# A change to a kernel

A Trainium2 kernel in raw Bass. Each change is traced through the code before it is run; then its result is given, and at the end why.

## The inputs

From the reference program:

~~~python
kernel_name = 'mk_adaln_attn_ffn_d1_seqx_r4_7dde50'
~~~

The reference program's inputs, by name, type and shape:

~~~text
x: float32 [4, 512, 512]
fside_BxSxS_0: float32 [4, 512, 512]
cond_512: float32 [4, 128]
L0_cond_w: float32 [512]
L0_cond_u: float32 [512]
L0_attn_Wq: float32 [512, 2048]
L0_attn_bq: float32 [2048]
L0_attn_Wk: float32 [512, 2048]
L0_attn_bk: float32 [2048]
L0_attn_Wv: float32 [512, 2048]
L0_attn_bv: float32 [2048]
L0_attn_Wo: float32 [2048, 512]
L0_attn_bo: float32 [512]
L0_cond2_w: float32 [512]
L0_cond2_u: float32 [512]
L0_ffn_gate_w: float32 [512, 32]
L0_ffn_w_gate: float32 [32, 512, 352]
L0_ffn_w_up: float32 [32, 512, 352]
L0_ffn_w_down: float32 [32, 352, 512]
L0_ffn_sw_gate: float32 [512, 704]
L0_ffn_sw_up: float32 [512, 704]
L0_ffn_sw_down: float32 [704, 512]
~~~

## The kernel

This version passes the check below. Parts that the changes do not touch are left out, as marked.

~~~python
import numpy as np
import concourse.bass as bass
from concourse import mybir
from contextlib import ExitStack
F32 = mybir.dt.float32
F32R = mybir.dt.float32r
BF16 = mybir.dt.bfloat16
I32 = mybir.dt.int32
U32 = mybir.dt.uint32
ALU = mybir.AluOpType
ACT = mybir.ActivationFunctionType
AX = mybir.AxisListType
P = 128
B, S, C = 4, 512, 512
KC = C // P
TC = S // P
T = B * S
NT = T // P
H, D = 16, 128
HG = 4
NG = H // HG
TD = 128
E, M = 32, 352
SH = 2 * M
NGRP, GSEL, TOPK = 4, 2, 6
EPG = E // NGRP
MCH = [(0, 128), (128, 128), (256, 96)]
SCH = [(128 * i, min(128, SH - 128 * i)) for i in range(-(-SH // P))]
NBLK = (T * TOPK + E * P - 1) // P
NBLK_ROOM = NBLK + 3
SCALE = 1.0 / float(np.sqrt(np.float32(D)))
NEG = -1.0e30
V_BQ, V_BK, V_BV, V_W1, V_W2, V_U1, V_U2, V_BO, V_N = 0, 16, 32, 48, 52, 56, 60, 64, 68
CREDIT = 2
def done(n):
    return n + (1 + CREDIT)
def pipeline(eng, total, unroll, depth, step):
    ahead = -(-depth // unroll) * unroll
    def peeled(n):
        def tile(k):
            m = n - k
            return (m, m % 2, m // 2, m % unroll) if 0 <= m < total else None
        return tile
    def looped(i, u):
        def tile(k):
            m = u - k
            return unroll * i + m, m % 2, (unroll // 2) * i + m // 2, m % unroll
        return tile
    for n in range(ahead):
        step(peeled(n))
    with eng.Fori(ahead // unroll, total // unroll) as i:
        for u in range(unroll):
            step(looped(i, u))
    for n in range(total // unroll * unroll, total + depth):
        step(peeled(n))
def chunk(tensor, n):
    return tensor[:].rearrange("p b k s -> p (b k) s")[:, bass.ds(n, 1), :].rearrange("p o s -> p (o s)")
def first_gate(nc, keep, x, fs, cond, w1, u1, bq, bk, bv, bo, w2, u2):
    ident, cols, bqs, par1, par2, one = (keep[k] for k in ("ident", "cols", "bqs", "par1", "par2", "one"))
    ch, cl, x1 = keep["ch"], keep["cl"], keep["x1"]
    with ExitStack() as ctx:
        sb = lambda n, s, d=F32: ctx.enter_context(nc.sbuf_tensor(n, s, d))
        sem = lambda n: ctx.enter_context(nc.semaphore(n))
        two = lambda n: sb(n, [P, 2, S])
        kin, xin = sb("kin0", [P, KC, TC, P]), sb("xin0", [P, KC, TC, P])
        rows = sb("rows", [V_N, P])
        te = sb("te", [P, B, TD])
        small = sb("small", [P, 64])
        kt, ek, eu, ekv, dl, dk = (two(f"g0_{n}") for n in ("kt", "ek", "eu", "ekv", "dl", "dk"))
        nf, nb, df, db = (two(f"g0_{n}") for n in ("nf", "nb", "df", "db"))
        ps = lambda n, w=S: ctx.enter_context(nc.psum_tensor(n, [P, w], F32))
        psk = [ps(f"psk{i}") for i in range(2)]
        psx = [ps(f"psx{i}") for i in range(KC)]
        dec, psv = ps("decay0_ps", KC), ps("psv", V_N)
        v_in, te_in = sem("v_in"), sem("te_in")
        k_in, x_in = [sem("k_in_first"), sem("k_in_rest")], sem("x_in")
        ident_steps, cols_done = sem("ident_steps"), sem("cols_done")
        t_chain, s_chain = sem("time_steps"), sem("decay_steps")
        k_T, x_T, kt_done, min_done, exp_done = (sem(n) for n in ("k_T", "x_T", "kt0_done", "min0_done", "exp0_done"))
        products_done, scan_done, sums_done = sem("products0_done"), sem("scan0_done"), sem("sums0_done")
        factor_steps, c_steps, hi_done = (sem(n) for n in ("factor0_steps", "c0_steps", "c0_hi"))
        block = ctx.enter_context(nc.Block())
        vec = [(V_BQ, bq, 16), (V_BK, bk, 16), (V_BV, bv, 16), (V_W1, w1, 4), (V_W2, w2, 4), (V_U1, u1, 4),
               (V_U2, u2, 4), (V_BO, bo, 4)]
        column = lambda v, i: v[0, :, i * P:(i + 1) * P].rearrange("(t p) c -> p t c", p=P)
        @block.sync
        def _(sp):
            sp.dma_start(te[:], cond.partition_broadcast(P)).then_inc(te_in, 16)
            for at, v, n in vec:
                sp.dma_start(rows[at:at + n, :], v.rearrange("(r p) -> r p", p=P)).then_inc(v_in, 16)
            for i in range(KC):
                sp.dma_start(xin[:, i, :, :], column(x, i)).then_inc(x_in, 16)
        @block.gpsimd
        def _(pool):
            nc.gpsimd.memset(ident[:], 0.0).then_inc(ident_steps, 1)
            pool.wait_ge(ident_steps, 1)
            nc.gpsimd.affine_select(out=ident[:], in_=ident[:], compare_op=ALU.not_equal, fill=1.0, base=0,
                                    pattern=[[-1, P]], channel_multiplier=1).then_inc(ident_steps, 1)
            tt = nc.gpsimd.tensor_tensor
            def products(n):
                p = n % 2
                pool.wait_ge(exp_done, n + 1)
                if n >= 2:
                    pool.wait_ge(scan_done, n - 1)
                    pool.wait_ge(sums_done, 2 * (n - 1))
                tt(ekv[:, p, :], ek[:, p, :], kt[:, p, :], ALU.mult).then_inc(products_done, 1)
                tt(dl[:, p, :], eu[:, p, :], ek[:, p, :], ALU.subtract).then_inc(products_done, 1)
                pool.wait_ge(products_done, 3 * n + 2)
                tt(dk[:, p, :], dl[:, p, :], kt[:, p, :], ALU.mult).then_inc(products_done, 1)
            def sums(n):
                p = n % 2
                pool.wait_ge(scan_done, n + 1)
                tt(nb[:, p, :], nf[:, p, :], nb[:, p, :], ALU.add)
                tt(db[:, p, :], df[:, p, :], db[:, p, :], ALU.add).then_inc(sums_done, 1)
                pool.wait_ge(sums_done, 2 * n + 1)
                pool.wait_ge(products_done, 3 * n + 3)
                tt(nf[:, p, :], nb[:, p, :], dk[:, p, :], ALU.add)
                tt(df[:, p, :], db[:, p, :], dl[:, p, :], ALU.add).then_inc(sums_done, 1)
            products(0)
            for n in range(KC):
                if n + 1 < KC:
                    products(n + 1)
                sums(n)
        @block.tensor
        def _(pe):
            pe.wait_ge(ident_steps, 2)
            def keys(n):
                pe.wait_ge(k_in[min(n, 1)], 16 if n == 0 else 16 * (KC - 1))
                if n >= 2:
                    pe.wait_ge(kt_done, n - 1)
                for t in range(TC):
                    last = nc.tensor.transpose(psk[n % 2][:, t * P:(t + 1) * P], kin[:, n, t, :], ident[:])
                last.then_inc(k_T, 1)
            keys(0)
            pe.wait_ge(v_in, 16 * len(vec))
            nc.tensor.transpose(psv[:], rows[:], ident[0:V_N, 0:V_N]).then_inc(x_T, 1)
            for n in range(KC):
                if n + 1 < KC:
                    keys(n + 1)
                pe.wait_ge(x_in, 16 * KC)
                for t in range(TC):
                    last = nc.tensor.transpose(psx[n][:, t * P:(t + 1) * P], xin[:, n, t, :], ident[:])
                last.then_inc(x_T, 1)
        @block.scalar
        def _(act):
            for i in range(KC):
                act.dma_start(kin[:, i, :, :], column(fs, i)).then_inc(k_in[min(i, 1)], 16)
            def keys(n):
                act.wait_ge(k_T, n + 1)
                if n >= 2:
                    act.wait_ge(products_done, 3 * (n - 1))
                nc.scalar.activation(kt[:, n % 2, :], psk[n % 2][:], ACT.Copy).then_inc(kt_done, 1)
            def exponentials(n):
                p = n % 2
                act.wait_ge(min_done, n + 1)
                nc.scalar.activation(ek[:, p, :], ek[:, p, :], ACT.Exp)
                nc.scalar.activation(eu[:, p, :], eu[:, p, :], ACT.Exp).then_inc(exp_done, 1)
            def factor(n):
                act.wait_ge(x_T, n + 2)
                nc.scalar.activation(x1[:, n, :], psx[n][:], ACT.Copy)
                nc.scalar.activation(psx[n][:], psx[n][:], ACT.Exp, scale=-1.0).then_inc(factor_steps, 1)
                act.wait_ge(factor_steps, 2 * n + 1)
                nc.scalar.activation(psx[n][:], psx[n][:], ACT.Identity, bias=one[:]).then_inc(factor_steps, 1)
            act.wait_ge(x_T, 1)
            nc.scalar.activation(cols[:], psv[:], ACT.Copy).then_inc(cols_done, 1)
            act.wait_ge(cols_done, 1)
            nc.scalar.activation(small[:, 0:8], cols[:, V_W1:V_W1 + 8], ACT.Exp).then_inc(s_chain, 1)
            act.wait_ge(s_chain, 1)
            nc.scalar.activation(small[:, 8:16], small[:, 0:8], ACT.Exp, scale=-1.0).then_inc(s_chain, 1)
            keys(0)
            act.wait_ge(t_chain, 1)
            nc.scalar.activation(small[:, 20:24], small[:, 16:20], ACT.Exp, scale=-1.0).then_inc(s_chain, 1)
            exponentials(0)
            for n in range(KC):
                if n + 1 < KC:
                    keys(n + 1)
                    exponentials(n + 1)
                factor(n)
                if n >= 1:
                    act.wait_ge(c_steps, 3 * n)
                    nc.scalar.activation(ch[:, 0, n - 1, :], psx[n - 1][:], ACT.Copy).then_inc(hi_done, 1)
            act.wait_ge(c_steps, 3 * KC)
            nc.scalar.activation(ch[:, 0, KC - 1, :], psx[KC - 1][:], ACT.Copy).then_inc(hi_done, 1)
        @block.vector
        def _(dve):
            nc.vector.memset(one[:], 1.0)
            dve.wait_ge(te_in, 16)
            nc.vector.tensor_reduce(small[:, 16:20], te[:], AX.X, ALU.add).then_inc(t_chain, 1)
            dve.wait_ge(cols_done, 1)
            def minima(n):
                p = n % 2
                dve.wait_ge(kt_done, n + 1)
                if n >= 2:
                    dve.wait_ge(products_done, 3 * (n - 1))
                    dve.wait_ge(scan_done, n - 1)
                nc.vector.tensor_scalar(ek[:, p, :], kt[:, p, :], 30.0, None, ALU.min)
                nc.vector.tensor_scalar(eu[:, p, :], kt[:, p, :], cols[:, V_U1 + n:V_U1 + n + 1], 30.0, ALU.add,
                                        ALU.min).then_inc(min_done, 1)
            def low(n):
                dve.wait_ge(hi_done, n + 1)
                nc.vector.tensor_tensor(cl[:, 0, n, :], psx[n][:], ch[:, 0, n, :].bitcast(F32), ALU.subtract)
            def scans(n):
                p = n % 2
                dve.wait_ge(products_done, 3 * n + 1)
                if n >= 2:
                    dve.wait_ge(c_steps, 3 * (n - 1))
                col = dec[:, n:n + 1].broadcast_to([P, S])
                for f, b, src in ((nf, nb, ekv), (df, db, ek)):
                    nc.vector.tensor_tensor_scan(f[:, p, :], col, src[:, p, :], 0.0, ALU.mult, ALU.add)
                    last = nc.vector.tensor_tensor_scan(b[:, p, ::-1], col, src[:, p, ::-1], 0.0, ALU.mult, ALU.add)
                last.then_inc(scan_done, 1)
            def fraction(n):
                p = n % 2
                dve.wait_ge(sums_done, 2 * n + 2)
                dve.wait_ge(factor_steps, 2 * n + 2)
                nc.vector.scalar_tensor_tensor(out=df[:, p, :], in0=df[:, p, :], scalar=1e-8, in1=psx[n][:],
                                               op0=ALU.max, op1=ALU.mult).then_inc(c_steps, 1)
                dve.wait_ge(c_steps, 3 * n + 1)
                nc.vector.reciprocal(psx[n][:], df[:, p, :]).then_inc(c_steps, 1)
                dve.wait_ge(c_steps, 3 * n + 2)
                nc.vector.scalar_tensor_tensor(out=psx[n][:], in0=nf[:, p, :], scalar=par1[:, 0, n, 2:3], in1=psx[n][:],
                                               op0=ALU.mult, op1=ALU.mult).then_inc(c_steps, 1)
            minima(0)
            dve.wait_ge(s_chain, 3)
            nc.vector.tensor_scalar(small[:, 24:28], small[:, 20:24], 1.0, None, ALU.add).then_inc(t_chain, 1)
            dve.wait_ge(t_chain, 2)
            nc.vector.reciprocal(small[:, 28:32], small[:, 24:28]).then_inc(t_chain, 1)
            dve.wait_ge(t_chain, 3)
            nc.vector.tensor_scalar(small[:, 32:36], small[:, 28:32], 0.5, 0.5, ALU.mult, ALU.add)
            nc.vector.tensor_scalar(small[:, 36:40], small[:, 28:32], 0.2, 0.8, ALU.mult, ALU.add).then_inc(t_chain, 1)
            dve.wait_ge(t_chain, 4)
            for l, par in enumerate((par1, par2)):
                nc.vector.tensor_tensor(par[:, :, :, 0], small[:, 32:36].unsqueeze(2).broadcast_to([P, B, KC]),
                                        small[:, 8 + 4 * l:12 + 4 * l].unsqueeze(1).broadcast_to([P, B, KC]), ALU.mult)
                u_row = (V_U1, V_U2)[l]
                nc.vector.tensor_copy(par[:, :, :, 1], cols[:, u_row:u_row + KC].unsqueeze(1).broadcast_to([P, B, KC]))
                nc.vector.tensor_copy(par[:, :, :, 2], small[:, 36:40].unsqueeze(2).broadcast_to([P, B, KC]))
            nc.vector.tensor_scalar(bqs[:], cols[:, V_BQ:V_BQ + H], SCALE, None, ALU.mult).then_inc(t_chain, 1)
            dve.wait_ge(t_chain, 5)
            nc.vector.tensor_copy(dec[:], par1[:, 0, :, 0]).then_inc(t_chain, 1)
            dve.wait_ge(t_chain, 6)
            for n in range(KC):
                if n + 1 < KC:
                    minima(n + 1)
                scans(n)
                if n >= 1:
                    fraction(n - 1)
                if n >= 2:
                    low(n - 2)
            fraction(KC - 1)
            low(KC - 2)
            low(KC - 1)
S_BANKS = ((0, 2), (3,), (1,))
P_AT = [0, 128, 384, 768]
P_N = 1280
T_BANKS = ((0,), (1, 3), (2,))
T_AT = {0: 0, 1: 512, 3: 896, 2: 1024}
TURNS = {"a": (0, 1), "b": (2,)}
NIT = B * NG
NQ = NIT - NG
NFIRST = (B - 2) * NG
PE_START = "Xk".split()
ACT_START = "u u u u u u u u u u u u u u u u gk ge".split()
DVE_START = "gm".split()
POOL_START = "u u u u u u u u u u u u u u u u p1 p2 p3".split()
SP_START = "u u u u u u u u u u u u u u u u Nx U U U U".split()
AHEAD = 4
PE_ORDER = "S0 V0 V1 V2 a0 Xx S1 b0 V3 Q0 K2 A0 a1 Q1 b1 S2 K3 A1 Q2 S3 a2 k0 b2 Q3 A2 Xk a3 k1 b3 P0 A3 P1 R0 R1 O2 O3".split()
ACT_ORDER = "u u u E0 V0 u N0 V1 V2 a0 gx E1 V3 r2 u r3 u b0 N1 K2 Q0 u a1 A0 u u gc u Q1 b1 E2 u K3 N2 A1 u u Q2 a2 E3 b2 k0 N3 Q3 A2 a3 gk u b3 u k1 A3 h0 ge u h1".split()
DVE_ORDER = "M0 ga i0 V0 gb V1 V2 a0 M1 i1 V3 gd gr b0 gR gf K2 a1 M2 A0 b1 ha i2 K3 hb A1 M3 a2 i3 b2 k0 A2 a3 b3 gm k1 A3 O0 hd O1 hr hR hf O2 O3".split()
POOL_ORDER = "u u u s1 u u u r2 r3 u u u u u cl u s2 u u u h0 p2 p1 u h1 p3".split()
SP_ORDER = "f Nk o z0 u u u Nx Tx u u z1 u s0 u u s1 u u z2 u sc lc s2 u U s3 z3 lq U U U".split()
UNITS = "O3 O2 K2 O1 K3 Q1 v0 k0 v1 Q2 O0 Q3 k1 v3 q0 v2".split()
RING = 4
def unit_of(it, w):
    kind, at = w[0].upper(), it if w[0].isupper() else it + 1
    there = -NG <= at < NQ if kind == "Q" else 0 <= at < NIT
    return (kind, int(w[1]), at) if there else None
def weight_stream():
    return [u for it in range(-NG - 1, NIT) for u in (unit_of(it, w) for w in UNITS) if u]
def projections():
    seq = []
    for it in range(-NG - 1, NIT):
        for e in PE_START if it < -NG else PE_ORDER:
            kind, h = e[0], e[1]
            if kind == "Q" and it < NQ:
                seq.append(("Q", HG * (it + NG) + int(h)))
            elif kind in "VK" and it >= 0:
                seq.append((kind, HG * it + int(h)))
            elif kind == "k" and 0 <= it + 1 < NIT:
                seq.append(("K", HG * (it + 1) + int(h)))
            elif (kind == "P" or e in ("O2", "O3")) and it >= 0:
                seq.append(("O", HG * it + int(h)))
            elif e == "Xx" and it < NFIRST:
                seq.append(("x", it + NG))
            elif e == "Xk" and it + 1 < NIT:
                seq.append(("k", it + 1 + NG))
    return seq
def split_products(nc, out, highs_lows, start, stop):
    terms = [(a, b) for (ah, al), (bh, bl) in highs_lows for a, b in ((ah, bh), (ah, bl), (al, bh))]
    for i, (a, b) in enumerate(terms):
        last = nc.tensor.matmul(out, a, b, start=start and i == 0, stop=stop and i == len(terms) - 1)
    return last
def attention(nc, keep, dr, x, fs, wq, wk, wv, wo):
    ident, cols, bqs, par1, par2, one = (keep[k] for k in ("ident", "cols", "bqs", "par1", "par2", "one"))
    ch, cl, x1 = keep["ch"], keep["cl"], keep["x1"]
    with ExitStack() as ctx:
        sb = lambda n, s, d=F32: ctx.enter_context(nc.sbuf_tensor(n, s, d))
        sem = lambda n: ctx.enter_context(nc.semaphore(n))
        ps = lambda n: ctx.enter_context(nc.psum_tensor(n, [P, S], F32))
        ring = sb("w_ring", [P, RING, S])
        qk_w = {w: (sb(f"w{w}_high", [P, n, KC, P], F32R), sb(f"w{w}_low", [P, n, KC, P], F32R)) for w, n in (("Q", 1), ("K", 2))}
        vo_w = {w: (sb(f"w{w}_high", [P, KC, HG * D], F32R), sb(f"w{w}_low", [P, KC, HG * D], F32R)) for w in "VO"}
        kin, xin = sb("k_rows", [P, TC, P]), sb("x_rows", [P, TC, P])
        qo, qraw = sb("q_out", [P, S]), sb("q_raw", [P, H, P])
        qh, ql = sb("q_high", [P, 2, S], F32R), sb("q_low", [P, 2, S], F32R)
        kh, kl = sb("k_high", [P, 2, S], F32R), sb("k_low", [P, 2, S], F32R)
        xst, chst, clst = sb("x_stage", [P, S]), sb("c_high_stage", [P, S], F32R), sb("c_low_stage", [P, S], F32R)
        vh, vl = sb("v_high", [P, TC, HG * D], F32R), sb("v_low", [P, TC, HG * D], F32R)
        prob = sb("prob", [P, 2, P_N])
        pth, ptl = sb("pT_high", [P, P_N], F32R), sb("pT_low", [P, P_N], F32R)
        oth, otl = sb("oT_high", [P, HG, S], F32R), sb("oT_low", [P, HG, S], F32R)
        nmax, rsum, rinv = sb("neg_max", [P, 2, TC]), sb("row_sum", [P, 2, TC]), sb("row_inv", [P, 2, TC])
        identb, maskb = sb("ident_b", [P, P], BF16), sb("mask_b", [P, P], BF16)
        zero = sb("zero_row", [P, C])
        kt, ek, ekv, dl1, dk1, dl2, dk2 = (sb(f"g_{n}", [P, S]) for n in ("kt", "ek", "ekv", "dl1", "dk1", "dl2", "dk2"))
        nf, nb, df, db, ex = (sb(f"g_{n}", [P, S]) for n in ("nf", "nb", "df", "db", "ex"))
        pj = [ps("proj0"), ps("proj1")]
        pss = [ps(f"scores{i}") for i in range(3)]
        pst = [ps("weights_T0"), ps("weights_T1")]
        psa = ps("average_T")
        u_in, u_hi, u_lo = [sem(f"unit_in{i}") for i in range(RING)], sem("unit_high"), sem("unit_low")
        q_in, q_out, q_hi, q_lo = sem("q_raw_in"), sem("q_stored"), sem("q_high_done"), sem("q_low_done")
        xt_out, c_out, c_in, acc_in = sem("xT_stored"), sem("c_stored"), sem("c_loaded"), sem("x1_loaded")
        k_in, x_in, f_out, x1_out = sem("k_rows_in"), sem("x_rows_in"), sem("f2_stored"), sem("x1_stored")
        consts, filled = sem("consts_done"), sem("slots_filled")
        mm = {w: sem(f"{w}_mm") for w in "QKVO"}
        q_left = sem("q_left")
        hi = {w: sem(f"{w}_high_done") for w in "KV"}
        ev = {w: sem(f"{w}_left") for w in "KVO"}
        k_T, x_T, kt_done, factor = sem("k_T"), sem("x_T"), sem("kt_done"), sem("factor_steps")
        s_mm, s_max, s_exp, s_rec, s_norm = (sem(n) for n in ("scores_mm", "max_done", "exp_done", "rinv_done", "norm_done"))
        t_mm, t_hi, t_lo = sem("pT_mm"), sem("pT_high_done"), sem("pT_low_done")
        a_mm, a_hi, a_lo = sem("avg_mm"), sem("oT_high_done"), sem("oT_low_done")
        min_done, ge_done = sem("min_done"), sem("gate_exp_done")
        ekv_done, extra1_steps, extra2_steps = sem("ekv_done"), sem("extra1_steps"), sem("extra2_steps")
        scan1, sums1_steps, inverse1, c_done, c_hi, c_lo = (
            sem(n) for n in ("scan1", "sums1_steps", "inverse1_steps", "c_done", "c_hi", "c_lo"))
        scan2, sums2_steps, inverse2, f_done = (sem(n) for n in ("scan2", "sums2_steps", "inverse2_steps", "f_done"))
        block = ctx.enter_context(nc.Block())
        FILLS = (NIT + NG) * 4
        FILL = NBLK_ROOM * P // FILLS
        FP = 104
        TQ = S // H
        assert FILL * FILLS == NBLK_ROOM * P and FILL % FP == 0
        stream = weight_stream()
        unit_at = {u: i for i, u in enumerate(stream)}
        seq = projections()
        seq_at = {u: i for i, u in enumerate(seq)}
        bank = lambda kind, n: pj[seq_at[kind, n] % 2]
        decay = lambda layer, b, i: (par1, par2)[layer][:, b, i, 0:1].broadcast_to([P, S])
        gate_batch = lambda it: (it // NG + 2) % B
        def w_source(w, h, it):
            g = it % NG
            at = (g * HG + h) * D
            if w in "QK":
                return (wq if w == "Q" else wk)[:, at:at + D].rearrange("(k p) m -> p k m", p=P)
            if w == "V":
                return wv[h * P:(h + 1) * P, g * HG * D:(g + 1) * HG * D]
            return wo[at:at + D, :]
        def w_split(w, h, it, part):
            if w in "QK":
                return qk_w[w][part][:, h % 2 if w == "K" else 0, :, :].rearrange("p k m -> p (k m)")
            return vo_w[w][part][:, h, :]
        def c_dest(it, part):
            return (chst, clst)[part][:] if it >= 0 else (ch, cl)[part][:, 1, it % KC, :]
        head = lambda t, n: t[:, n % 2, :].rearrange("p (t j) -> p t j", j=H)
        head_raw = lambda n: qraw[:, :, n % HG * TQ:(n % HG + 1) * TQ].rearrange("p j t -> p t j")
        def wait_after(eng, s, n):
            if n > 0:
                eng.wait_ge(s, n)
        @block.sync
        def _(sp):
            def load_unit(u):
                if u is None:
                    return
                i, (w, h, _) = unit_at[u], u
                wait_after(sp, u_lo, i - RING + 1)
                dst = ring[:, i % RING, :]
                if w in "QK":
                    dst = dst.rearrange("p (k m) -> p k m", k=KC)
                sp.dma_start(dst, w_source(*u)).then_inc(u_in[i % RING], 16)
            def load_k(it):
                if it < NIT:
                    wait_after(sp, k_T, it + NG)
                    i = it % KC
                    sp.dma_start(kin[:], fs[gate_batch(it), :, i * P:(i + 1) * P].rearrange("(t p) c -> p t c", p=P)).then_inc(k_in, 16)
            def load_x(it):
                if it < NFIRST:
                    wait_after(sp, x_T, it + NG)
                    i = it % KC
                    sp.dma_start(xin[:], x[gate_batch(it), :, i * P:(i + 1) * P].rearrange("(t p) c -> p t c", p=P)).then_inc(x_in, 16)
            def store_xT(it):
                if it < NFIRST:
                    i = it % KC
                    sp.wait_ge(factor, 2 * (it + NG) + 1)
                    sp.dma_start(dr["xT"][gate_batch(it), :, i * S:(i + 1) * S], xst[:]).then_inc(xt_out, 16)
            def store_c(it):
                if 0 <= it < NFIRST:
                    i, b = it % KC, gate_batch(it)
                    sp.wait_ge(c_lo, it + NG + 1)
                    for h, part in enumerate((chst, clst)):
                        sp.dma_start(dr["cT"][b, :, (h * KC + i) * S:(h * KC + i + 1) * S], part[:].bitcast(F32)).then_inc(c_out, 16)
            def load_c(it):
                if 0 <= it < NFIRST and it % NG == NG - 1:
                    b = gate_batch(it)
                    sp.wait_ge(c_out, 32 * KC * (b - 1))
                    sp.wait_ge(mm["K"], HG * NG * (b - 1))
                    sp.wait_ge(mm["V"], HG * NG * (b - 1))
                    for h, part in enumerate((ch, cl)):
                        sp.dma_start(part[:, b % 2, :, :].rearrange("p k s -> p (k s)").bitcast(F32),
                                     dr["cT"][b, :, h * KC * S:(h + 1) * KC * S]).then_inc(c_in, 16)
            def store_q(it, h):
                if it < NQ:
                    n = HG * (it + NG) + h
                    sp.wait_ge(q_left, n + 1)
                    j = n % H
                    sp.dma_start(dr["q"][n // H, :, :, P * j:P * (j + 1)].rearrange("g p m -> p g m"),
                                 qo[:].rearrange("p (g m) -> p g m", g=NG)).then_inc(q_out, 16)
            def load_q(it):
                if 0 <= it < NIT:
                    wait_after(sp, q_lo, HG * it)
                    if it % NG == 0:
                        sp.wait_ge(q_out, 16 * H * (it // NG + 1))
                    sp.dma_start(qraw[:].rearrange("p j t -> p (j t)"), dr["q"][it // NG, it % NG]).then_inc(q_in, 16)
            def store_f2(it):
                if it >= 0:
                    sp.wait_ge(f_done, it + 1)
                    sp.dma_start(dr["f2"][KC * gate_batch(it) + it % KC], nb[:]).then_inc(f_out, 16)
            def store_x1(b):
                sp.wait_ge(ev["O"], HG * NG * (b + 1))
                sp.dma_start(dr["x1"][b].rearrange("p (k s) -> p k s", k=KC), x1[:]).then_inc(x1_out, 16)
            def next_x1(it):
                if it % NG == 0 and it > 0:
                    b = it // NG
                    store_x1(b - 1)
                    sp.wait_ge(xt_out, 16 * KC * b)
                    sp.wait_ge(x1_out, 16 * b)
                    sp.dma_start(x1[:], dr["xT"][b].rearrange("p (k s) -> p k s", k=KC)).then_inc(acc_in, 16)
            sp.wait_ge(consts, 1)
            load_k(-NG)
            for it in range(-NG - 1, NIT):
                units, ahead = iter(UNITS if it < -NG else UNITS[AHEAD:]), iter(UNITS)
# ... lines 454 to 486 left out
        def _(pool):
            tt = nc.gpsimd.tensor_tensor
            def split_low(u):
                if u is None:
                    return
                i = unit_at[u]
                pool.wait_ge(u_hi, i + 1)
                tt(w_split(*u, 1), ring[:, i % RING, :], w_split(*u, 0).bitcast(F32), ALU.subtract).then_inc(u_lo, 1)
            def split_queries(n):
                pool.wait_ge(q_hi, n + 1)
                tt(head(ql, n), head_raw(n), head(qh, n).bitcast(F32), ALU.subtract).then_inc(q_lo, 1)
            def weighted_keys(j):
                pool.wait_ge(ge_done, j + 1)
                wait_after(pool, scan1, min(j, NFIRST + NG))
                wait_after(pool, scan2, j - NG)
                tt(ekv[:], ek[:], kt[:], ALU.mult).then_inc(ekv_done, 1)
            def extra(j, count, dl, dk, steps):
                pool.wait_ge(ge_done, j + 1)
                tt(dl[:], dl[:], ek[:], ALU.subtract).then_inc(steps, 1)
                pool.wait_ge(steps, 2 * count + 1)
                tt(dk[:], dl[:], kt[:], ALU.mult).then_inc(steps, 1)
            def sums(count, scan, steps, extra_steps, dl, dk):
                pool.wait_ge(scan, count + 1)
                tt(nb[:], nf[:], nb[:], ALU.add)
                tt(db[:], df[:], db[:], ALU.add).then_inc(steps, 1)
                pool.wait_ge(steps, 2 * count + 1)
                pool.wait_ge(extra_steps, 2 * count + 2)
                tt(nf[:], nb[:], dk[:], ALU.add)
                tt(df[:], db[:], dl[:], ALU.add).then_inc(steps, 1)
# ... lines 516 to 546 left out
        def _(pe):
            pe.wait_ge(consts, 5)
            def take_bank(kind, n):
                i = seq_at[kind, n]
                if i >= 2:
                    before, m = seq[i - 2]
                    if before in "KVO":
                        pe.wait_ge(ev[before], m + 1)
                    elif before == "Q":
                        pe.wait_ge(q_left, m + 1)
                    else:
                        pe.wait_ge(*((factor, 2 * m + 1) if before == "x" else (kt_done, m + 1)))
                return pj[i % 2]
            def project(w, n, b, u):
                pe.wait_ge(u_lo, unit_at[u] + 1)
                out = take_bank(w, n)
                wh, wl = qk_w[w]
                slot = n % 2 if w == "K" else 0
                split_products(nc, out[:], [((wh[:, slot, k, :], wl[:, slot, k, :]), (ch[:, b % 2, k, :], cl[:, b % 2, k, :]))
                                            for k in range(KC)], True, True).then_inc(mm[w], 1)
            def queries(it, h):
                b = it // NG + 1
                if b == 1:
                    pe.wait_ge(c_lo, KC)
                elif b > 1:
                    pe.wait_ge(c_in, 32 * (b - 1))
                project("Q", HG * (it + NG) + h, b, ("Q", h, it))
            def values(n):
                it, t = divmod(n, HG)
                b = it // NG
                pe.wait_ge(u_lo, max(unit_at["V", k, it] for k in range(KC)) + 1)
                out, ts = take_bank("V", n), slice(t * P, (t + 1) * P)
                wh, wl = vo_w["V"]
                split_products(nc, out[:], [((ch[:, b % 2, k, ts], cl[:, b % 2, k, ts]), (wh[:, k, :], wl[:, k, :]))
                                            for k in range(KC)], True, True).then_inc(mm["V"], 1)
# ... lines 582 to 597 left out
            def transposes(n, turns):
                pe.wait_ge(s_norm, n + 1)
                for x_ in turns:
                    turn = 3 * n + x_
                    wait_after(pe, t_lo, turn - 1)
                    at = 0
                    for j in T_BANKS[x_]:
                        for i in range(j, TC):
                            last = nc.tensor.transpose(pst[turn % 2][:, at:at + P],
                                                       prob[:, n % 2, P_AT[i] + j * P:P_AT[i] + (j + 1) * P], ident[:])
                            at += P
                    last.then_inc(t_mm, 1)
            def average(n):
                it, h = divmod(n, HG)
                pe.wait_ge(ev["V"], HG * it + HG)
                pe.wait_ge(t_lo, 3 * n + 3)
                wait_after(pe, a_lo, n)
                ds = slice(h * D, (h + 1) * D)
                for j in range(TC):
                    pt = slice(T_AT[j], T_AT[j] + (TC - j) * P)
                    last = split_products(nc, psa[:, j * P:], [((vh[:, j, ds], vl[:, j, ds]), (pth[:, pt], ptl[:, pt]))],
                                          j == 0, j == TC - 1)
                last.then_inc(a_mm, 1)
# ... lines 621 to 634 left out
            def gate_rows(kind, j):
                rows, loaded, left = (kin, k_in, k_T) if kind == "k" else (xin, x_in, x_T)
                pe.wait_ge(loaded, 16 * (j + 1))
                out = take_bank(kind, j)
                for t in range(TC):
                    last = nc.tensor.transpose(out[:, t * P:(t + 1) * P], rows[:, t, :], ident[:])
                last.then_inc(left, 1)
# ... lines 642 to 681 left out
        def _(act):
            def split_high(u):
                if u is None:
                    return
                i, (w, h, it) = unit_at[u], u
                act.wait_ge(u_in[i % RING], 16 * (i // RING + 1))
                if w == "Q":
                    wait_after(act, mm["Q"], HG * (it + NG) + h)
                elif w == "K":
                    wait_after(act, mm["K"], HG * it + h - 1)
                else:
                    wait_after(act, mm[w], HG * it)
                nc.scalar.activation(w_split(*u, 0), ring[:, i % RING, :], ACT.Copy).then_inc(u_hi, 1)
            def keys(n):
                g, h = (n // HG) % NG, n % HG
                act.wait_ge(mm["K"], n + 1)
                wait_after(act, s_mm, 3 * (n - 1))
                nc.scalar.activation(kh[:, h % 2, :], bank("K", n)[:], ACT.Identity,
                                     bias=cols[:, V_BK + g * HG + h:V_BK + g * HG + h + 1]).then_inc(hi["K"], 1)
            def queries(n):
                j = n % H
                act.wait_ge(mm["Q"], n + 1)
                wait_after(act, q_out, 16 * n)
                nc.scalar.activation(qo[:], bank("Q", n)[:], ACT.Identity, bias=bqs[:, j:j + 1], scale=SCALE).then_inc(q_left, 1)
            def split_queries(n):
                act.wait_ge(q_in, 16 * (n // HG + 1))
                wait_after(act, s_mm, 3 * (n - 1))
                nc.scalar.activation(head(qh, n), head_raw(n), ACT.Copy).then_inc(q_hi, 1)
            def values(n):
                it, t = divmod(n, HG)
                act.wait_ge(mm["V"], n + 1)
                wait_after(act, a_mm, HG * it)
                nc.scalar.activation(vh[:, t, :], bank("V", n)[:], ACT.Copy).then_inc(hi["V"], 1)
            def exponentials(n):
                wait_after(act, t_mm, 3 * (n - 1))
                for x_, tiles in enumerate(S_BANKS):
                    act.wait_ge(s_max, 3 * n + x_ + 1)
                    at = 0
                    for i in tiles:
                        w = (i + 1) * P
                        last = nc.scalar.activation(prob[:, n % 2, P_AT[i]:P_AT[i] + w], pss[x_][:, at:at + w], ACT.Exp,
                                                    bias=nmax[:, n % 2, i:i + 1], accum_out=rsum[:, n % 2, i:i + 1])
                        at += w
                    last.then_inc(s_exp, 1)
            def normalise(n):
                act.wait_ge(s_rec, n + 1)
                for i in range(TC):
                    w = prob[:, n % 2, P_AT[i]:P_AT[i] + (i + 1) * P]
                    last = nc.scalar.activation(w, w, ACT.Copy, scale=rinv[:, n % 2, i:i + 1])
                last.then_inc(s_norm, 1)
            def weights_T(n, turns):
                wait_after(act, a_mm, n)
                for x_ in turns:
                    tiles = T_BANKS[x_]
                    at, w = T_AT[tiles[0]], sum((TC - j) * P for j in tiles)
                    act.wait_ge(t_mm, 3 * n + x_ + 1)
                    nc.scalar.activation(pth[:, at:at + w], pst[(3 * n + x_) % 2][:, 0:w], ACT.Copy).then_inc(t_hi, 1)
            def averaged(n):
                it, h = divmod(n, HG)
                g = it % NG
                wait_after(act, mm["O"], HG * it)
                act.wait_ge(a_mm, n + 1)
                nc.scalar.activation(oth[:, h, :], psa[:], ACT.Identity,
                                     bias=cols[:, V_BV + g * HG + h:V_BV + g * HG + h + 1]).then_inc(a_hi, 1)
            def gate_keys(it):
                act.wait_ge(k_T, it + NG + 1)
                wait_after(act, ekv_done, it + NG)
                wait_after(act, extra1_steps, 2 * min(it + NG, NFIRST + NG))
                wait_after(act, extra2_steps, 2 * it)
                nc.scalar.activation(kt[:], bank("k", it + NG)[:], ACT.Copy).then_inc(kt_done, 1)
            def gate_exponentials(it):
                act.wait_ge(min_done, it + NG + 1)
                nc.scalar.activation(ek[:], ek[:], ACT.Exp)
                if it < NFIRST:
                    last = nc.scalar.activation(dl1[:], dl1[:], ACT.Exp)
                if it >= 0:
                    last = nc.scalar.activation(dl2[:], dl2[:], ACT.Exp)
                last.then_inc(ge_done, 1)
            def gate_factor(it):
                n, i = it + NG, it % KC
                act.wait_ge(x_T, n + 1)
                wait_after(act, xt_out, 16 * n)
                nc.scalar.activation(xst[:], bank("x", n)[:], ACT.Copy)
                wait_after(act, c_lo, n)
                nc.scalar.activation(ex[:], bank("x", n)[:], ACT.Exp, scale=-1.0).then_inc(factor, 1)
                act.wait_ge(factor, 2 * n + 1)
                nc.scalar.activation(ex[:], ex[:], ACT.Identity, bias=one[:]).then_inc(factor, 1)
            def gate_high(it):
                act.wait_ge(c_done, it + NG + 1)
                wait_after(act, c_out, 32 * it)
                nc.scalar.activation(c_dest(it, 0), ex[:], ACT.Copy).then_inc(c_hi, 1)
# ... lines 773 to 819 left out
            def keys(n):
                g, h = (n // HG) % NG, n % HG
                dve.wait_ge(hi["K"], n + 1)
                stt(out=kl[:, h % 2, :], in0=bank("K", n)[:], scalar=cols[:, V_BK + g * HG + h:V_BK + g * HG + h + 1],
                    in1=kh[:, h % 2, :].bitcast(F32), op0=ALU.add, op1=ALU.subtract).then_inc(ev["K"], 1)
            def values(n):
                t = n % HG
                dve.wait_ge(hi["V"], n + 1)
                tt(vl[:, t, :], bank("V", n)[:], vh[:, t, :].bitcast(F32), ALU.subtract).then_inc(ev["V"], 1)
            def output(n):
                it, t = divmod(n, HG)
                acc = x1[:, t, :]
                dve.wait_ge(mm["O"], n + 1)
                if it % NG:
                    dve.wait_ge(ev["O"], n - HG + 1)
                elif it:
                    dve.wait_ge(acc_in, 16 * (it // NG))
                tt(acc, bank("O", n)[:], acc, ALU.add).then_inc(ev["O"], 1)
            def maxima(n):
                wait_after(dve, s_exp, 3 * (n - 1))
                for x_, tiles in enumerate(S_BANKS):
                    dve.wait_ge(s_mm, 3 * n + x_ + 1)
                    at = 0
                    for i in tiles:
                        last = nc.vector.tensor_reduce(nmax[:, n % 2, i:i + 1], pss[x_][:, at:at + (i + 1) * P], AX.X, ALU.max,
                                                       negate=True)
                        at += (i + 1) * P
                    last.then_inc(s_max, 1)
            def inverse(n):
                dve.wait_ge(s_exp, 3 * n + 3)
                wait_after(dve, s_norm, n - 1)
                nc.vector.reciprocal(rinv[:, n % 2, :], rsum[:, n % 2, :]).then_inc(s_rec, 1)
            def weights_T(n, turns):
                for x_ in turns:
                    tiles = T_BANKS[x_]
                    at, w = T_AT[tiles[0]], sum((TC - j) * P for j in tiles)
                    dve.wait_ge(t_hi, 3 * n + x_ + 1)
                    tt(ptl[:, at:at + w], pst[(3 * n + x_) % 2][:, 0:w], pth[:, at:at + w].bitcast(F32),
                       ALU.subtract).then_inc(t_lo, 1)
            def averaged(n):
                it, h = divmod(n, HG)
                g = it % NG
                dve.wait_ge(a_hi, n + 1)
                stt(out=otl[:, h, :], in0=psa[:], scalar=cols[:, V_BV + g * HG + h:V_BV + g * HG + h + 1],
                    in1=oth[:, h, :].bitcast(F32), op0=ALU.add, op1=ALU.subtract).then_inc(a_lo, 1)
            def minima(it):
                i = it % KC
                dve.wait_ge(kt_done, it + NG + 1)
                wait_after(dve, sums1_steps, 2 * min(it + NG, NFIRST + NG))
                wait_after(dve, sums2_steps, 2 * it)
                last = ts(ek[:], kt[:], 30.0, None, ALU.min)
                if it < NFIRST:
                    last = ts(dl1[:], kt[:], cols[:, V_U1 + i:V_U1 + i + 1], 30.0, ALU.add, ALU.min)
                if it >= 0:
                    last = ts(dl2[:], kt[:], cols[:, V_U2 + i:V_U2 + i + 1], 30.0, ALU.add, ALU.min)
                last.then_inc(min_done, 1)
            def scans(layer, it, f, b, src, last):
                d = decay(layer, gate_batch(it), it % KC)
                scan(f[:], d, src[:], 0.0, ALU.mult, ALU.add)
                ins = scan(b[:, ::-1], d, src[:, ::-1], 0.0, ALU.mult, ALU.add)
                if last:
                    ins.then_inc(last, 1)
# ... lines 882 to 958 left out
POOL_ITEMS = 2
def route_and_shared_up(nc, keep, dr, gate_w, sw_gate, sw_up):
    xT, ident, cols, hsh, wts, slot, tab, blocks = (
        keep[k] for k in ("xT", "ident", "cols", "hsh", "wts", "slot", "tab", "blocks"))
    with ExitStack() as ctx:
        sb = lambda n, s, d=F32: ctx.enter_context(nc.sbuf_tensor(n, s, d))
        sem = lambda n: ctx.enter_context(nc.semaphore(n))
        ps = lambda n, s=(P, S): ctx.enter_context(nc.psum_tensor(n, list(s), F32))
# ... lines 967 to 972 left out
        identb, onesb, before = sb("identb4", [P, P], BF16), sb("onesb", [P, P], BF16), sb("before", [P, P], BF16)
        iota_e, iota_g, iota_q, iota_p = sb("iota_e", [P, E]), sb("iota_g", [P, NGRP]), sb("iota_q", [P, NT]), sb("iota_p", [P, 1])
        sg, us = sb("silu_g", [P, 2, S]), sb("up_out", [P, 2, S])
        with ExitStack() as first:
            sf = lambda n, s, d=F32: first.enter_context(nc.sbuf_tensor(n, s, d))
# ... lines 978 to 981 left out
        with ExitStack() as second:
            sf = lambda n, s, d=F32: second.enter_context(nc.sbuf_tensor(n, s, d))
# ... lines 984 to 995 left out
        with ExitStack() as third:
            sf = lambda n, s, d=F32: third.enter_context(nc.sbuf_tensor(n, s, d))
# ... lines 998 to 1013 left out
        st_in, sidx_done, sent = [sem("stage_in0"), sem("stage_in1")], sem("slot_stage_done"), [sem("sent0"), sem("sent1")]
        block = ctx.enter_context(nc.Block())
        def wait_hidden(eng, m, i, p):
            if m < POOL_ITEMS:
                eng.wait_ge(h_pool, B * m + 2 * i + (p + 1))
            else:
                eng.wait_ge(h_pool, B * POOL_ITEMS + 2)
                eng.wait_ge(h_dve, B * (m - POOL_ITEMS) + 2 * i + (p + 1))
# ... lines 1022 to 1026 left out
            def load_x1(b):
                sp.dma_start(xT[:, b, :, :], dr["x1"][b].rearrange("p (k s) -> p k s", k=KC)).then_inc(x1_in, 16)
            def load_shared(m):
                at, n = SCH[m]
                if m >= 2:
                    sp.wait_ge(w_lo, m - 1)
                for i, w in enumerate((sw_gate, sw_up)):
                    sp.dma_start(wraw[:, m % 2, i, :, 0:n], w[:, at:at + n].rearrange("(k p) m -> p k m", p=P)).then_inc(w_in[m % 2], 16)
# ... lines 1035 to 1057 left out
            def stage_rows(i, first):
                for p in range(2):
                    if not first:
                        sp.wait_ge(sent[p], 16 * TOPK * i)
                    sp.dma_start(stage[:, p, :], dr["x2"][bass.ds(2 * P * i + p * P, P), :]).then_inc(st_in[p], 16)
# ... lines 1063 to 1088 left out
            def send_rows(i, first):
                for p in range(2):
                    if not first:
                        pool.wait_ge(sent[p], 16 * TOPK * i)
                    pool.sem_inc(pool_steps, 1)
                    nc.gpsimd.tensor_copy(sidx[:, p, :], slot[:, bass.ds(2 * i + p, 1), :].rearrange("p o k -> p (o k)")).then_inc(sidx_done, 1)
                    pool.wait_ge(sidx_done, 2 * i + (p + 1))
                    pool.wait_ge(st_in[p], 16 * i + 16)
                    pool.sem_inc(pool_steps, 1)
                    for k in range(TOPK):
                        pool.indirect_dma_start(dr["xs"], bass.IndirectOffsetOnAxis(ap=sidx[:, p, k:k + 1], axis=0),
                                                stage[:, p, :], None).then_inc(sent[p], 16)
# ... lines 1101 to 1161 left out
            def split_high(m):
                n = SCH[m][1]
                act.wait_ge(w_in[m % 2], 32 * (m // 2 + 1))
                if m >= 2:
                    act.wait_ge(u_mm, B * (m - 1))
                nc.scalar.activation(wh[:, m % 2, :, :, 0:n], wraw[:, m % 2, :, :, 0:n], ACT.Copy).then_inc(w_hi, 1)
# ... lines 1168 to 1212 left out
            def then(ins):
                steps[0] += 1
                ins.then_inc(r, 1)
                dve.wait_ge(r, steps[0])
# ... lines 1217 to 1223 left out
            def split_low(m):
                n = SCH[m][1]
                dve.wait_ge(w_hi, m + 1)
                for j in range(2):
                    last = tt(wl[:, m % 2, j, :, 0:n], wraw[:, m % 2, j, :, 0:n], wh[:, m % 2, j, :, 0:n].bitcast(F32), ALU.subtract)
                last.then_inc(w_lo, 1)
            split_low(0)
            def rows_out(b, half):
                for i in range(2 * half, 2 * half + 2):
                    dve.wait_ge(tok_st[i % 2], 32 * b + (16 * half + 16))
                    dve.wait_ge(tok_T, TC * b + (2 * TC + i + 1))
                    nc.vector.tensor_copy(tok[:, i % 2, :], pst[:]).then_inc(tok_ev, 1)
# ... lines 1236 to 1330 left out
W_UP, W_DOWN, W_N = KC * M, 2 * KC * M, 2 * KC * M + len(MCH) * C
W_PARTS = ((0, W_UP, 1), (W_UP, W_DOWN, 1), (W_DOWN, W_N, 2))
def experts(nc, keep, dr, w_gate, w_up, w_down):
    ident, tab, blocks = keep["ident"], keep["tab"], keep["blocks"]
    with ExitStack() as ctx:
        sb = lambda n, s, d=F32: ctx.enter_context(nc.sbuf_tensor(n, s, d))
        sem = lambda n: ctx.enter_context(nc.semaphore(n))
        ps = lambda n, s=S: ctx.enter_context(nc.psum_tensor(n, [P, s], F32))
# ... lines 1339 to 1353 left out
        d_mm, y_ev, pool_steps = sem("down_mm"), sem("rows_left"), keep["pool_steps"]
        block = ctx.enter_context(nc.Block())
        @block.sync
        def _(sp):
            with sp.Fori(0, E) as e:
                one = lambda w: w[bass.ds(e, 1)]
                def free(i):
                    sp.wait_ge(w_split, len(W_PARTS) * e + (i + 2))
# ... lines 1362 to 1372 left out
        def _(pool):
# ... lines 1374 to 1376 left out
            def split(e, p, free):
                if free is not None:
                    used = pool.value_load(blocks[0:1, bass.ds(free, 1)], min_val=1, max_val=NBLK)
                for i, (at, to, dmas) in enumerate(W_PARTS):
                    if free is not None and i != 1:
                        pool.wait_ge(gu_mm if i == 0 else d_mm, used + CREDIT)
                    pool.wait_ge(w_in[i], 16 * dmas * e + 16 * dmas)
                    pool.sem_inc(pool_steps, 1)
                    nc.gpsimd.tensor_scalar(wh[:, p, at:to], raw[:, at:to], 1.0, 1.0, ALU.mult, ALU.mult).then_inc(w_hi, 1)
                    pool.wait_ge(w_hi, len(W_PARTS) * e + (i + 1))
                    nc.gpsimd.tensor_tensor(wl[:, p, at:to], raw[:, at:to], wh[:, p, at:to].bitcast(F32),
                                            ALU.subtract).then_inc(w_split, 1)
# ... lines 1389 to 1441 left out
            def load(n, p):
                act.dma_start(xg[:, p, :], dr["xs"][bass.ds(P * n, P), :]).then_inc(xg_in[p], 16)
# ... lines 1444 to 1497 left out
def combine(nc, keep, dr, sw_down, out):
    xT, ident, hsh, wts, slot = (keep[k] for k in ("xT", "ident", "hsh", "wts", "slot"))
    NS = len(SCH)
    with ExitStack() as ctx:
        sb = lambda n, s, d=F32: ctx.enter_context(nc.sbuf_tensor(n, s, d))
        sem = lambda n: ctx.enter_context(nc.semaphore(n))
# ... lines 1504 to 1510 left out
        pso = [ctx.enter_context(nc.psum_tensor(f"out_ps{i}", [P, S], F32)) for i in range(2)]
# ... lines 1512 to 1515 left out
        pool_steps, act_steps = keep["pool_steps"], keep["act_steps"]
        block = ctx.enter_context(nc.Block())
        tail = SCH[-1][1]
        def loop(eng, step):
            with eng.Fori(0, B) as b:
                for t in range(TC):
                    step(TC * b + t, t % 2, (TC // 2) * b + t // 2, b, t)
        @block.sync
        def _(sp):
            for p in range(2):
                sp.sem_inc(o_out[p], 16)
            sp.dma_start(raw[:, 0:NS - 1, :], sw_down[0:(NS - 1) * P, :].rearrange("(k p) c -> p k c", p=P)).then_inc(w_in, 16)
            sp.dma_start(raw[0:tail, NS - 1, :], sw_down[(NS - 1) * P:, :]).then_inc(w_in, 16)
            def step(n, p, half, b, t):
                sp.wait_ge(o_done, done(n))
                sp.dma_start(out[bass.ds(b, 1), t * P:(t + 1) * P, :].rearrange("o p c -> p (o c)"), ob[:, p, :]).then_inc(o_out[p], 16)
            loop(sp, step)
            for p in range(2):
                sp.wait_ge(o_out[p], 16 * NT // 2 + 16)
        @block.gpsimd
        def _(pool):
            def step(n, p, half, b, t):
                pool.wait_ge(o_done, done(n - 2))
                if not (isinstance(half, int) and half == 0):
                    pool.wait_ge(y_in[p], 16 * TOPK * half)
                pool.sem_inc(pool_steps, 1)
                nc.gpsimd.tensor_copy(sidx[:, p, :], slot[:, bass.ds(n, 1), :].rearrange("p o k -> p (o k)")).then_inc(idx_done, 1)
                pool.wait_ge(idx_done, n + 1)
                pool.sem_inc(pool_steps, 1)
                for k in range(TOPK):
                    pool.indirect_dma_start(yk[:, p, k, :], None, dr["ys"],
                                            bass.IndirectOffsetOnAxis(ap=sidx[:, p, k:k + 1], axis=0)).then_inc(y_in[p], 16)
# ... lines 1548 to 1556 left out
            def step(n, p, half, b, t):
                pe.wait_ge(lo, done(n))
                pe.wait_ge(o_done, done(n - 2))
                parts = [((hh[0:w, p, c, :], hl[0:w, p, c, :]), (wh[0:w, c, :], wl[0:w, c, :])) for c, (at, w) in enumerate(SCH)]
                split_products(nc, pso[p][:], parts[:1], True, False)
                pe.wait_ge(x_c, done(n))
                for k in range(KC):
                    nc.tensor.matmul(pso[p][:, k * P:(k + 1) * P], xc[:, p, k, :], ident[:], start=False, stop=False)
                split_products(nc, pso[p][:], parts[1:], False, True).then_inc(o_mm, 1)
# ... lines 1566 to 1573 left out
            def step(n, p, half, b, t):
                act.wait_ge(o_mm, done(n - 2))
                act.sem_inc(act_steps, 1)
                ts = bass.ds(S * b + t * P, P)
                nc.scalar.activation(hh[:, p, 0:NS - 1, :], hsh[:, 0:NS - 1, ts], ACT.Copy)
                nc.scalar.activation(hh[0:tail, p, NS - 1, :], hsh[0:tail, NS - 1, ts], ACT.Copy).then_inc(hi, 1)
                nc.scalar.activation(xc[:, p, :, :], xT[:, bass.ds(b, 1), :, t * P:(t + 1) * P].rearrange("p o k s -> p (o k) s"),
                                     ACT.Copy).then_inc(x_c, 1)
# ... lines 1582 to 1613 left out
def build(nc, x, fs, cond, w1, u1, wq, bq, wk, bk, wv, bv, wo, bo, w2, u2,
          gate_w, w_gate, w_up, w_down, sw_gate, sw_up, sw_down, out, stages=9):
    top = ExitStack()
    dram = lambda n, s, d=F32: nc.dram_tensor(n, s, d, kind="Internal").ap()
# ... lines 1618 to 1627 left out
    with top:
        sb = lambda n, s, d=F32: top.enter_context(nc.sbuf_tensor(n, s, d))
        keep = dict(
            ident=sb("ident", [P, P]),
            cols=sb("cols", [P, V_N]),
            pool_steps=top.enter_context(nc.semaphore("pool_steps")),
            act_steps=top.enter_context(nc.semaphore("act_steps")),
        )
        with ExitStack() as two:
            s2 = lambda n, s, d=F32: two.enter_context(nc.sbuf_tensor(n, s, d))
# ... lines 1638 to 1647 left out
        if stages >= 4:
            with ExitStack() as moe:
                s3 = lambda n, s, d=F32: moe.enter_context(nc.sbuf_tensor(n, s, d))
# ... lines 1651 to 1661 left out
_INS = ['x', 'fside_BxSxS_0', 'cond_512', 'L0_cond_w', 'L0_cond_u', 'L0_attn_Wq', 'L0_attn_bq', 'L0_attn_Wk',
# ... lines 1663 to 1665 left out
def kernel(**inputs):
# ... lines 1667 to 1670 left out
    for name in _INS:
        a = np.ascontiguousarray(inputs[name])
        arrays[name] = a
        args.append(nc.dram_tensor(name, a.shape, mybir.dt.from_np(a.dtype), kind="ExternalInput").ap())
    args.append(nc.dram_tensor("out", (B, S, C), F32, kind="ExternalOutput").ap())
    build(nc, *args)
    r = run_bass_kernel_spmd(nc, [arrays], core_ids=[0])
    return r.results[0]["out"]
~~~

## The check

Each version is built for the chip and then run in the instruction-level simulator with its race detector on. The run must end, and the outputs must be finite and agree with the reference within bounds. A version can fail by a data race, a semaphore race, a deadlock, NaN or inf, wrong values, a read of memory that it has not written, or a refusal by the build. The simulator fills memory that was never written with NaN and refuses most reads of bytes that still belong to an earlier tile. The race detector takes semaphore waits and drains, with what follows from them, as order. Queue order serves between TensorE's matmuls and transposes, except in the row-tile case below; on another engine it does not order a compute instruction's write after an earlier compute instruction's read, whatever the distance. It also counts as data races, when nothing orders them, two engines on one PSUM bank and 32-partition quadrant, reads included; two matmuls from different row tiles of one tiling mode into one bank and quadrant; and two Pool instructions in which different Q7 cores both read or both write the same 16 partitions, the cores being counted from each operand's start partition. A wait on an engine's compute instruction covers its earlier compute instructions. Most reads of SBUF or PSUM bytes last written under another tensor's name are refused, padding included.

## Change 1, to the kernel above

~~~diff
--- before.py
+++ after.py
@@ -60,7 +60,10 @@
     ch, cl, x1 = keep["ch"], keep["cl"], keep["x1"]
     with ExitStack() as ctx:
         sb = lambda n, s, d=F32: ctx.enter_context(nc.sbuf_tensor(n, s, d))
-        sem = lambda n: ctx.enter_context(nc.semaphore(n))
+        used = []
+        def sem(n):
+            used.append(nc.alloc_semaphore("g0_" + n))
+            return used[-1]
         two = lambda n: sb(n, [P, 2, S])
         kin, xin = sb("kin0", [P, KC, TC, P]), sb("xin0", [P, KC, TC, P])
         rows = sb("rows", [V_N, P])
@@ -250,6 +253,7 @@
             fraction(KC - 1)
             low(KC - 2)
             low(KC - 1)
+    nc.clear_and_free_semaphores(used)
 S_BANKS = ((0, 2), (3,), (1,))
 P_AT = [0, 128, 384, 768]
 P_N = 1280
~~~

### Trace

1. The diff, hunk by hunk.
 - Hunk 1, in `first_gate`: `sem` stops entering `nc.semaphore(n)` on `ctx`. It calls `nc.alloc_semaphore("g0_" + n)`, appends to a new list `used`, and returns the handle.
 - Hunk 2: after the `with ExitStack()` body ends, `nc.clear_and_free_semaphores(used)` is added. No buffer, bank, shape, index or wait value changes.

2. Handles and names. Could a handle be missed, or a name clash? Each call appends once and returns `used[-1]`. The calls are `v_in`, `te_in`, two in `k_in`, `x_in`, `ident_steps`, `cols_done`, `t_chain`, `s_chain`, five from `k_T` to `exp_done`, three from `products_done`, and three from `factor_steps`: 2+3+2+2+5+3+3 = 20 semaphores. Their prefixed names are distinct. `g0_kt` among the tensors differs from `g0_kt0_done`. `used` is defined before the first call and is still in scope after the `with`. This closes.

3. Counts inside the block. Does any wait change? For n = 0, `keys(0)` waits `k_in[0]` at 16. For n = 1, 2, 3 it waits `k_in[1]` at 48, from three loads. `x_in` reaches 64, `v_in` 128, `c_steps` 12 and `products_done` 12. The last `low(3)` waits `hi_done` at 4. All increments come from the same lines as before, so the block ends as before provided its semaphores begin at 0.

4. Is the clear ordered after those waits? The `block` context is entered on `ctx` and exits before the new line. In `first_gate`, the last DVE writes are `cl[:, 0, n, :]` in `low`, with no `then_inc`. Attention reads `cl` through `project` for batch 0, and in the printed lines `queries` adds no wait for b == 0. Passing under the race detector therefore indicates that the end of a block orders engines against later work. The clear, issued after that end, follows the waits and increments of the first gate. This side closes.

5. Is the clear ordered before the next users of the same hardware semaphores? The call also frees them, and the Trainium skill gives 256 hardware semaphores per NeuronCore, so numbers freed in this call may be given to `attention`. It allocates first `u_in[0..3]`, then `unit_high`, `unit_low` and so on. Values left by the first gate are nonzero: `v_in` 128, `te_in` 16, `k_in[0]` 16, `k_in[1]` 48.

6. Following it on one engine pair. The clear has to execute on some engine's queue. ACT's first unit in attention is `split_high`, whose first wait is `act.wait_ge(u_in[i % RING], 16 * (i // RING + 1))`, that is 16 for i = 0. If `unit_in0` takes a number left at 16 or more, that wait can pass before the clear lands, and the ring slot is read before its load. PE's first wait, `pe.wait_ge(consts, 5)`, has the same exposure if `consts` takes, say, `c_steps` at 12. `sp.wait_ge(consts, 1)` does too.

7. Does anything printed hold the other engines until the clear? The Trainium skill's overview says engines run in parallel with their own instruction streams and synchronise only through semaphores. The block's closing order comes before the clear, not after it. No barrier is written after the new line, and `attention` begins with allocations and then its block. A clear on one queue does not hold back a wait on another. Only the clearing engine's own later instructions, and what waits on them, follow it.

8. Could the helper or the block's entry carry a barrier? Neither body is printed, and the left-out `build` lines could hold one between calls. Whether freed numbers are handed out next is also unprinted. If numbers are not reused, or a barrier is included, the change is inert. The printed text shows neither.

9. DMA side. In attention, `u_in` and `k_in` rise by DMA completions. A late clear could erase such an increment and stall a wait. On SP these loads follow `sp.wait_ge(consts, 1)`, so this loss is less immediate than the early wait.

10. Weighing. The counts within `first_gate` hold, and the clear is ordered after them. The exposed place is the interval between the clear and attention's first waits and increments on other engines, with no printed line joining them. A clear unordered with a wait is met first, ahead of any stale read that would follow. The forecast is a semaphore race, with room for a barrier in the unseen helper.

Verdict before the run: it fails with a semaphore race (chance of passing: 36 in 100).

### Result

The version failed with a semaphore race.

~~~text
SemaphoreRace: SP (I-355) waits for semaphore $120 consts_done >= 1 but is not ordered after Pool (I-350) (cleared it to 0), which can make it false again: on hardware the wait may pass before that, after it, or never.
~~~

## Trying a fix

Step 6 names this wait: `sp.wait_ge(consts, 1)` is SP's I-355 on $120, `consts_done`, and Pool's I-350 is the clear from `nc.clear_and_free_semaphores(used)`. A barrier directly after that line would hold every engine until Pool has cleared.

~~~diff
--- before.py
+++ after.py
@@ -255,4 +255,5 @@
             low(KC - 1)
     nc.clear_and_free_semaphores(used)
+    nc.all_engine_barrier()
 S_BANKS = ((0, 2), (3,), (1,))
 P_AT = [0, 128, 384, 768]
~~~

The end of the block orders the first gate's waits before the clear, and the barrier orders the clear before attention's first waits and increments on all five engines, its DMA increments included. The clear and the reuse of freed numbers stay. What remains is whether the barrier waits for Pool's clear to finish and not merely to issue, and whether later phases mind the recycled numbers. Neither looks likely to fail. Chance of passing: 88 in 100.

The patched version passed the check.

The run confirms that an all-engine barrier directly after the clear ends the race, and that no second fault in this check was hidden behind it; the patched version was not run on a chip. The patch cures the fault and keeps the hand-made clear and the reuse of freed numbers. It gives up any overlap between the clear and attention's first instructions on the other engines. The printed lines show no other place that clears semaphores by hand.

## Why change 1 failed

The rule is the message's: a wait must not be left unordered with a clear that can make it false again. A wait on a reused number has to come after the clear, and the end of the first gate's block orders only what precedes the clear. In the passing kernel `sem` entered `nc.semaphore(n)` on `ctx`; what its exit emits is not printed.

A chip would likely be harmed: the overview page of the Trainium skill says that the engines run in parallel and synchronise only through semaphores, and the wait could pass on a count left by the first gate.

The trace in hindsight. Steps 5 to 7 decided it: freed numbers reused, the clear on one queue, no order towards the other engines. Step 6 names the very wait of the message, after the ACT and PE ones. The counts hold when recounted: 20 semaphores, `v_in` 128, `x_in` 64, `c_steps` and `products_done` 12.

Step 8's doubts are settled: the number is reused, and no barrier sits in the helper or the block's entry that orders SP after the clear. Steps 6 and 8 leaned on unseen helper behaviour, and step 6 on left-out ACT lines for its first unit. The early ring wait in step 6 and the lost increment in step 9 were not shown by a run; in the patched version the barrier stands ahead of both.

To carry over. When semaphores are cleared and freed by hand between two blocks, check that each wait on a reused number and each increment of it in the next block, a DMA's included, is ordered after the clear; the end of the earlier block orders only what precedes the clear.
